# A change to a kernel

A Trainium2 kernel in raw Bass. Each change is traced through the code before it is run; then its result is given, and at the end why.

## The inputs

From the reference program:

~~~python
kernel_name = 'mk_gnn_ffn_d1_gnn_r8_6ed4af'
~~~

The reference program's inputs, by name, type and shape:

~~~text
x: float32 [6250, 256]
src: int32 [206250]
dst: int32 [206250]
L0_gnn_W: float32 [256, 256]
L0_gnn_a_src: float32 [8, 32]
L0_gnn_a_dst: float32 [8, 32]
L0_gnn_gamma: float32 [256]
L0_gnn_beta: float32 [256]
L0_ffn_gate_w: float32 [256, 16]
L0_ffn_gate_b: float32 [16]
L0_ffn_w1: float32 [16, 256, 512]
L0_ffn_b1: float32 [16, 512]
L0_ffn_w2: float32 [16, 512, 256]
L0_ffn_b2: float32 [16, 256]
L0_ffn_gamma: float32 [256]
L0_ffn_beta: float32 [256]
~~~

## The kernel

This version passes the check below. Parts that the changes do not touch are left out, as marked.

~~~python
from contextlib import ExitStack
import concourse.bass as bass
import numpy as np
from concourse import mybir
F32 = mybir.dt.float32
BF16 = mybir.dt.bfloat16
I32 = mybir.dt.int32
I16 = mybir.dt.int16
U32 = mybir.dt.uint32
ALU = mybir.AluOpType
ACT = mybir.ActivationFunctionType
AX = mybir.AxisListType
P = 128
N, D = 6250, 256
E = 206250
HEADS, HD = 8, 32
TILES = (N + P - 1) // P
LAST = N - (TILES - 1) * P
FULL = TILES - 1
ROW = D + 2 * HEADS
SUM = D + HEADS
PROJ = D + 2 * HEADS
GRP = 7
NGRP = TILES // GRP
CHUNKS = (E + P - 1) // P
CB = (CHUNKS + P - 1) // P
CFULL = E // P
CREST = E - CFULL * P
EPAD = CB * P * P
NODST = 9999.0
NEVER = 20000.0
WCH = 34
WIN = WCH * P
GROUPS = (9, 9, 8, 8)
GSTART = (0, 9, 18, 26)
GMAX = max(GROUPS)
NG = len(GROUPS)
SPLIT = 3
ROWSTEPS = 8
QUAD = 2
DEPTH = 3
LINKS = 26
SLOPE = 0.2
IBLK = 1024
SEGS = 2 * TILES + 1
MAXSTEPS = TILES * (CHUNKS + 1) + QUAD
IBLKS = MAXSTEPS // IBLK + 2
EPS = 1e-5
EXPERTS, FF = 16, 512
KD, KF = D // P, FF // P
CAP = (N + P - 1) // P * P + P
PADROWS = EXPERTS * CAP
PADFFN = PADROWS + 2 * P
MAXFFN = 2 * N // P + EXPERTS
FFN_BODY = 4
FFN_LAG = 3
FFN_AHEAD = 3
FFN_SPARE = FFN_LAG + FFN_BODY + FFN_AHEAD
DROWS = PADFFN + FFN_SPARE * P
FFN_LIST = 128
LIST_AT = 4 * EXPERTS
DUMP = 2 * TILES * P
FFN_TILES = MAXFFN + FFN_LAG + FFN_BODY
MINFFN = 2 * N // P
SAFE = 60.0
FAR = 1e30
class Chain:
    def __init__(self, eng, sem):
        self.eng, self.sem, self.n, self.base = eng, sem, 0, 0
    def __call__(self, ins):
        self.n += 1
        ins.then_inc(self.sem, 1)
        self.eng.wait_ge(self.sem, self.base + self.n)
    def loop(self, it, first, per):
        self.start, self.per = self.n, per
        self.base = (it - first) * per
    def end(self, passes):
        assert self.n == self.start + self.per, (self.n, self.start, self.per)
        self.n, self.base = self.start + self.per * passes, 0
class Norms:
    def __init__(self, sem):
        self.var_ready, self.std_ready, self.scale_ready = sem("var_ready"), sem("std_ready"), sem("scale_ready")
def build(nc, x, src, dst, W, a_src, a_dst, gamma, beta, gate_w, gate_b, w1, b1, w2, b2, fgamma, fbeta, out, stage=9):
    ctx = ExitStack()
    with ctx:
        def sb(name, shape, dt=F32):
            return ctx.enter_context(nc.sbuf_tensor(name, shape, dt))
# ... lines 88 to 114 left out
        with ExitStack() as graph:
            acc = graph.enter_context(nc.sbuf_tensor("acc", [P, TILES, SUM], F32))
            finish.acc = acc
            with ExitStack() as first_tile, ExitStack() as edge:
# ... lines 119 to 124 left out
                dst_split = esb("dst_split", [P, TILES, SPLIT, 2 * HEADS], BF16)
                lo_f = esb("lo_f", [P, TILES])
                lo_i = esb("lo_i", [P, TILES], I32)
                with ExitStack() as lists:
# ... lines 129 to 139 left out
                    stage1(nc, x, src, dst, W, a_src, a_dst, table, src_pad, dst_pad, dst_half, x_all, acc, ident,
                           node_iota, node_id, neg_first, mean_var, rstd, nmr, norms, raw_sc, lo_f, lo_i,
                           chunk_range, unsorted, y_rows, listing, zeroed, finish, step_no, ones, turn)
                    opening = Opening(nc, first_tile, src_pad, dst_pad, dst_half, table, ident, lo_i, neg_main)
                    stage2(nc, opening, node_id, step_no, ones, turn, ident, table, schedule, zeroed, raw_sc, dst_tab, lo_f, chunk_range, unsorted, neg_first,
# ... lines 145 to 176 left out
def stage1(nc, x, src, dst, W, a_src, a_dst, table, src_pad, dst_pad, dst_half, x_all, acc, ident, node_iota, node_id,
           neg_first, mean_var, rstd, nmr, norms, raw_sc, lo_f, lo_i, chunk_range, unsorted, y_rows,
           listing, zeroed, finish, step_no, ones_2, turn):
    with ExitStack() as ctx:
# ... lines 181 to 253 left out
        def _(sp):
# ... lines 255 to 279 left out
            sp.dma_start(x_all[0:LAST, FULL, :], x[FULL * P:N, :]).then_inc(x_in[NGRP - 1], 16)
# ... lines 281 to 296 left out
        def _(pool):
# ... lines 298 to 322 left out
            pool.memset(turn[:, TILES:TILES + 1], -float(FULL)).then_inc(consts, 1)
# ... lines 324 to 378 left out
        def _(dve):
            link = Chain(dve, dve_chain)
            dve.memset(x_all[:, FULL, :], 0.0).then_inc(cleared, 1)
# ... lines 382 to 429 left out
            def tiles_of_chunks():
                dve.tensor_tensor(over_a[:, :, :], per_chunk(chunk_max[:, :]), per_tile(tile_first[:, :]), ALU.is_ge)
                link(dve.tensor_scalar(span[:, :], tile_first[:, :], float(P - 1), None, ALU.add))
# ... lines 433 to 441 left out
            def first_edges():
# ... lines 443 to 447 left out
                link(dve.tensor_scalar(parts[0:TILES, 1:2], parts[0:TILES, 1:2], float(P - 1), None, ALU.min))
# ... lines 449 to 451 left out
            def edge_starts():
# ... lines 453 to 456 left out
                link(dve.scalar_tensor_tensor(lo_f[:, :], ps_b[:, 0:TILES], float(P), span[:, :], ALU.mult, ALU.add))
                link(dve.tensor_copy(lo_i[:, :], lo_f[:, :]))
# ... lines 459 to 563 left out
def stage2(nc, opening, node_id, step_no, ones, turn, ident, table, schedule, zeroed, raw_sc, dst_tab, lo_f, chunk_range, unsorted, neg_first, neg_main, counts,
           seg_max, finish, gamma, beta, gate_w, gate_b):
    with ExitStack() as ctx:
# ... lines 567 to 575 left out
        ends = sb("ends", [P, 2, TILES])
# ... lines 577 to 589 left out
        best = sb("best", [P, 2, HEADS])
        best_all = sb("best_all", [P, 2, HEADS])
        best_col = sb("best_col", [2 * HEADS, 1])
        best_diag = sb("best_diag", [2 * HEADS, 2 * HEADS])
        ps_best = ctx.enter_context(nc.psum_tensor("ps_best", [P, 512], F32))
        ps_edges = ctx.enter_context(nc.psum_tensor("ps_edges", [P, 512], F32))
        apart = sb("apart", [P, HEADS])
        wide = sb("wide", [P, 1])
        scores = sb("scores", [P, TILES, 2 * HEADS])
        dve_chain = sem("dve_chain2")
        best_ready = sem("best_ready")
        best_turned = sem("best_turned")
        main_ready = sem("main_ready")
        scores_ready = sem("scores_ready2")
        scores_out = sem("scores_out")
        counts_ready = sem("counts_ready")
        list_ready = sem("list_ready")
        list_out = sem("list_out")
        list_kept = sem("list_kept")
        block = ctx.enter_context(nc.Block(no_gpsimd_drain=True))
        @block.gpsimd
        def _(pool):
            pool.wait_ge(scores_out, 16)
            opening.gathers(pool, 0)
        @block.scalar
        def _(act):
            opening.cast(act)
            opening.sources(act, ps_edges)
            act.wait_ge(main_ready, 1)
            opening.relative(act, ps_edges)
            opening.rows(act)
        @block.tensor
        def _(pe):
            pe.wait_ge(best_ready, 1)
            pe.transpose(ps_best[0:2 * HEADS, 0:P], best[:, :, :].rearrange("p a h -> p (a h)"), ident[:, :]).then_inc(best_turned, 1)
            pe.wait_ge(best_ready, 2)
            pe.matmul(ps_best[:, P:P + 2 * HEADS], ones[0:2 * HEADS, :], best_diag[:, :], start=True, stop=True).then_inc(best_turned, 1)
            opening.edges_up(pe, ps_edges)
        @block.vector
        def _(dve):
            link = Chain(dve, dve_chain)
            dve.tensor_reduce(best[:, 0, :], src_sc.rearrange("p t h -> p h t"), AX.X, ALU.max)
            link(dve.tensor_reduce(best[:, 1, :], src_sc.rearrange("p t h -> p h t"), AX.X, ALU.min))
            dve.tensor_scalar(best[:, 1, :], best[:, 1, :], -1.0, None, ALU.mult).then_inc(best_ready, 1)
            dve.wait_ge(best_turned, 1)
            link(dve.tensor_reduce(best_col[:, :], ps_best[0:2 * HEADS, 0:P], AX.X, ALU.max))
            dve.tensor_scalar(best_diag[:, :], ident[0:2 * HEADS, 0:2 * HEADS], best_col[:, 0:1], None, ALU.mult).then_inc(best_ready, 1)
            dve.tensor_copy(ends[:, 1, 0:FULL], lo_f[:, 1:TILES])
            dve.memset(ends[:, 1, FULL:TILES], float(E))
            dve.tensor_scalar(sorted_f[:, :], unsorted[:, :], -1.0, 1.0, ALU.mult, ALU.add)
            dve.tensor_scalar(neg_main[:, :], neg_first[:, :], 1.0, None, ALU.mult)
            dve.tensor_scalar(opening.neg_id[:, :], node_id[:, :], -1.0, None, ALU.mult)
            link(dve.tensor_scalar(ends[:, 0, :], lo_f[:, :], float(WIN), None, ALU.add))
            dve.wait_ge(best_turned, 2)
            link(dve.tensor_copy(best_all[:, :, :].rearrange("p a h -> p (a h)"), ps_best[:, P:P + 2 * HEADS]))
            most = best_all[:, 0, :].unsqueeze(1).to_broadcast([P, TILES, HEADS])
            dve.tensor_tensor(dst_tab[:, :, 0:HEADS], raw_sc[:, :, HEADS:2 * HEADS], most, ALU.add)
            link(dve.tensor_tensor(scores[:, :, 0:HEADS], src_sc, most, ALU.subtract))
            dve.tensor_scalar(scores[:, :, HEADS:2 * HEADS], scores[:, :, 0:HEADS], SLOPE, None, ALU.mult).then_inc(scores_ready, 1)
            link(dve.scalar_tensor_tensor(neg_main[:, :], neg_main[:, :], 1.0, unsorted[:, 0:1].to_broadcast([P, TILES]),
                                          ALU.mult, ALU.add))
            dve.scalar_tensor_tensor(neg_main[:, :], unsorted[:, 0:1].to_broadcast([P, TILES]), NEVER, neg_main[:, :],
                                          ALU.mult, ALU.add).then_inc(main_ready, 1)
            link(dve.tensor_scalar(mixed[:, 0, :], chunk_range[:, 0, :], -float(P), 4096.0 * P, ALU.mult, ALU.add))
            link(dve.tensor_scalar(mixed[:, 1, :], chunk_range[:, 1, :], float(P), None, ALU.mult))
            link(dve.tensor_tensor(mixed[:, :, :], mixed[:, :, :], ends[:, :, :], ALU.subtract))
            link(dve.tensor_tensor(begin[:, TILES + 1:S], ends[:, 1, :], lo_f[:, :], ALU.subtract))
            link(dve.tensor_scalar(steps_f[:, TILES + 1:S], begin[:, TILES + 1:S], float(WIN), sorted_f[:, :], ALU.min, ALU.mult))
            link(dve.scalar_tensor_tensor(ends[:, :, :].rearrange("p a t -> p (a t)"), mixed[:, :, :].rearrange("p a t -> p (a t)"),
                                          unsorted[:, :], ends[:, :, :].rearrange("p a t -> p (a t)"), ALU.mult, ALU.add))
            link(dve.tensor_copy(begin[:, 0:TILES], ends[:, 0, :]))
            link(dve.tensor_tensor(steps_f[:, 0:TILES], ends[:, 1, :], ends[:, 0, :], ALU.subtract))
            dve.memset(begin[:, TILES:TILES + 1], float(E))
            link(dve.memset(steps_f[:, TILES:TILES + 1], float(QUAD * P)))
            link(dve.tensor_copy(begin[:, TILES + 1:S], lo_f[:, :]))
            link(dve.tensor_scalar(steps_f[:, :], steps_f[:, :], 0.0, float(P - 1), ALU.max, ALU.add))
            link(dve.tensor_copy(steps_i[:, :], steps_f[:, :]))
            link(dve.tensor_scalar(steps_i[:, :], steps_i[:, :], P.bit_length() - 1, None, ALU.arith_shift_right))
            link(dve.tensor_copy(steps_f[:, :], steps_i[:, :]))
            link(dve.memset(first[:, 0:1], 0.0))
            link(dve.tensor_tensor_scan(first[:, 1:B], ones[:, 0:S], steps_f[:, :], 0.0, ALU.mult, ALU.add))
            link(dve.scalar_tensor_tensor(key[:, 0:S], first[:, 0:S], -float(P), begin[:, :], ALU.mult, ALU.add))
            link(dve.tensor_scalar(key[:, S:B], first[:, S:B], -float(P), float(E), ALU.mult, ALU.add))
            link(dve.tensor_copy(delta[:, 0:1], key[:, 0:1]))
            link(dve.tensor_tensor(delta[:, 1:B], key[:, 1:B], key[:, 0:S], ALU.subtract))
            link(dve.tensor_tensor(apart[:, :], best_all[:, 0, :], best_all[:, 1, :], ALU.add))
            link(dve.tensor_reduce(wide[:, :], apart[:, :], AX.X, ALU.max))
            link(dve.tensor_scalar(wide[:, :], wide[:, :], SAFE, None, ALU.is_gt))
            link(dve.tensor_scalar(apart[:, :], apart[:, :], wide[:, :], -1.0, ALU.mult, ALU.mult))
            link(dve.tensor_copy(seg_max[:, :, :], apart[:, :].unsqueeze(1).to_broadcast([P, TILES, HEADS])))
            link(dve.tensor_tensor(blk_f[:, 2:3], first[:, S:B], wide[:, :], ALU.mult))
            link(dve.tensor_tensor(blk_f[:, 1:2], blk_f[:, 2:3], first[:, TILES + 1:TILES + 2], ALU.max))
            link(dve.tensor_scalar(blk_f[:, 1:2], blk_f[:, 1:2], float(IBLK + ROWSTEPS), None, ALU.add))
            link(dve.tensor_scalar(blk_f[:, 0:1], first[:, TILES:TILES + 1], float(QUAD - 1), float(QUAD), ALU.add, ALU.max))
            link(dve.tensor_scalar(blk_f[:, 2:3], blk_f[:, 2:3], float(QUAD - 1), None, ALU.add))
            link(dve.tensor_copy(counts[:, 0:3], blk_f[:, 0:3]))
            dve.tensor_scalar(counts[:, 0:1], counts[:, 0:1], QUAD.bit_length() - 1, None, ALU.arith_shift_right).then_inc(counts_ready, 1)
            dve.tensor_scalar(counts[:, 2:3], counts[:, 2:3], QUAD.bit_length() - 1, None, ALU.arith_shift_right).then_inc(counts_ready, 1)
            dve.tensor_scalar(counts[:, 1:2], counts[:, 1:2], 10, None, ALU.arith_shift_right).then_inc(counts_ready, 1)
            dve.wait_ge(counts_ready, 3)
            blocks = dve.value_load(counts[0:1, 1:2], min_val=1, max_val=IBLKS)
            def segments(v):
                return v.unsqueeze(1).to_broadcast([P, K, B])
            def steps(v):
                return v.unsqueeze(2).to_broadcast([P, K, B])
            with dve.Fori(0, blocks) as b:
# ... lines 696 to 699 left out
                link(dve.scalar_tensor_tensor(res[:, :], step_no[:, :], float(P), res[:, :], ALU.mult, ALU.add))
                link(dve.tensor_scalar(res_i[:, 0, :], res[:, :], float(E), None, ALU.min))
                link(dve.tensor_tensor(at[:, :, :], ge[:, :, :], segments(turn[:, :]), ALU.mult))
                link(dve.tensor_reduce(res[:, :], at[:, :, :], AX.X, ALU.add))
                link(dve.tensor_scalar(res_i[:, 1, :], res[:, :], float(TILES - 1), None, ALU.min))
                link(dve.tensor_scalar(step_no[:, :], step_no[:, :], float(IBLK), None, ALU.add))
# ... lines 706 to 724 left out
class Opening:
    def __init__(self, nc, ctx, src_pad, dst_pad, dst_half, table, ident, lo_i, neg_main):
# ... lines 727 to 732 left out
        self.gat = sb("gat", [P, WCH, ROW])
        self.idx = [sb(f"idx{g}", [P, GROUPS[g]], I32) for g in range(NG)]
        self.edges_i, self.edges_f = sb("edge_rows", [2 * WCH, P], I32), sb("edge_rows_f", [2 * WCH, P])
        self.rel = sb("rel", [P, WCH])
        self.dst_half = dst_half
        self.dst_row, self.hotT, self.neg_id = sb("dst_row", [P, WIN], I16), sb("hotT", [P, WIN], BF16), sb("neg_id", [P, TILES])
# ... lines 739 to 741 left out
        self.landed = [sem(f"landed{g}") for g in range(NG)]
    def edges(self, sp):
        lo = sp.value_load(self.lo_i[0:1, 0:1], min_val=0, max_val=E)
        for i, v in enumerate((self.src_pad, self.dst_pad)):
            sp.dma_start(self.edges_i[i * WCH:(i + 1) * WCH, :],
                         v[bass.ds(lo, WIN)].rearrange("(r e) -> r e", e=P)).then_inc(self.edges_in, 16)
        sp.dma_start(self.dst_row[:, :], self.dst_half[bass.ds(lo, WIN)].unsqueeze(0).to_broadcast([P, WIN])).then_inc(self.row_in, 16)
# ... lines 749 to 756 left out
    def edges_up(self, pe, bank):
        pe.wait_ge(self.cast_ready, 1)
        pe.transpose(bank[:, D:D + 2 * WCH], self.edges_f[:, :], self.ident[0:2 * WCH, 0:2 * WCH]).then_inc(self.turned_up, 1)
    def sources(self, act, bank):
        act.wait_ge(self.turned_up, 1)
        for g in range(NG):
            act.activation(self.idx[g][:, :], bank[:, D + GSTART[g]:D + GSTART[g] + GROUPS[g]], ACT.Copy).then_inc(self.idx_ready, 1)
    def relative(self, act, bank):
        act.activation(self.rel[:, :], bank[:, D + WCH:D + 2 * WCH], ACT.Identity,
                       bias=self.neg_main[:, 0:1]).then_inc(self.rel_ready, 1)
    def gathers(self, pool, g):
        pool.wait_ge(self.idx_ready, g + 1)
        for k in range(GROUPS[g]):
            pool.indirect_dma_start(self.gat[:, GSTART[g] + k, :], None, self.table,
                                    bass.IndirectOffsetOnAxis(ap=self.idx[g][:, k:k + 1], axis=0)).then_inc(self.landed[g], 16)
# ... lines 772 to 796 left out
def bounds(nc, opening, table, schedule, src_pad, dst_pad, ident, node_iota, neg_first, dst_tab, dst_split, counts, seg_max):
    with ExitStack() as ctx:
# ... lines 799 to 808 left out
        hot = sb("hot_b", [P, P])
# ... lines 810 to 819 left out
        landed = [sem(f"landed_b{k}") for k in range(QUAD)]
# ... lines 821 to 838 left out
        def _(pool):
            opening.gathers(pool, 1)
            steps = step_count(pool)
            with pool.If(steps > 0):
                with pool.Fori(0, steps) as it:
                    pool.wait_ge(each.edges_in, it * (32 * QUAD) + 32 * QUAD)
                    pool.sem_inc(pool_turn, 1)
                    for k in range(QUAD):
                        pool.indirect_dma_start(gat[:, k, :], None, table,
                                                bass.IndirectOffsetOnAxis(ap=each.src_i[:, k:k + 1], axis=0)).then_inc(landed[k], 16)
        @block.tensor
        def _(pe):
            steps = step_count(pe)
            with pe.If(steps > 0):
                pe.wait_ge(ones_ready, 1)
                with pe.Fori(0, steps) as it:
                    for k in range(QUAD):
                        n = it * QUAD + k + 1
                        pe.wait_ge(hot_ready, n)
                        pe.transpose(ps_hot[:, 0:P], hot[:, :], ident[:, :]).then_inc(hot_tr, 1)
# ... lines 859 to 865 left out
        def _(dve):
# ... lines 867 to 869 left out
            with dve.If(steps > 0):
                def heads(v):
                    return v.unsqueeze(1).to_broadcast([P, HEADS // 2, P])
                def step(it, k):
# ... lines 874 to 876 left out
                    dve.tensor_tensor(hot[:, :], node_iota[:, :], rel[:, 0:1].to_broadcast([P, P]),
# ... lines 878 to 880 left out
                    dve.wait_ge(landed[k], it * 16 + 16)
# ... lines 882 to 911 left out
def overflow(nc, opening, table, schedule, src_pad, dst_pad, acc, ident, node_iota, neg_first, dst_tab, counts):
    with ExitStack() as ctx:
# ... lines 914 to 922 left out
        hot = sb("hot_o", [P, P])
# ... lines 924 to 926 left out
        msg = sb("msg_o", [P, SUM])
        spare = sb("spare_o", [P, 2])
        ps_hot = pb("ps_hot_o", [P, 512])
        ps_look = pb("ps_look_o", [P, 512])
        ps_sum = pb("ps_sum_o", [P, 512])
        landed = [sem(f"landed_o{k}") for k in range(QUAD)]
# ... lines 933 to 935 left out
        look_done = sem("look_done_o")
# ... lines 937 to 939 left out
        sum_done = sem("sum_done_o")
# ... lines 941 to 950 left out
        def _(pool):
            opening.gathers(pool, 2)
            with pool.Fori(0, step_count(pool)) as it:
                pool.wait_ge(each.edges_in, it * (32 * QUAD) + 32 * QUAD)
                pool.sem_inc(pool_turn, 1)
                for k in range(QUAD):
                    pool.indirect_dma_start(gat[:, k, :], None, table,
                                            bass.IndirectOffsetOnAxis(ap=each.src_i[:, k:k + 1], axis=0)).then_inc(landed[k], 16)
            opening.gathers(pool, 3)
        @block.scalar
        def _(act):
            act.preload_act_table(ACT.Exp)
            with act.Fori(0, step_count(act)) as it:
                for k in range(QUAD):
                    act.wait_ge(score_ready, it * QUAD + k + 1)
                    act.activation(msg[:, D:SUM], score[:, :], ACT.Exp).then_inc(weight_ready, 1)
        @block.tensor
        def _(pe):
            def step(it, k):
# ... lines 970 to 972 left out
                pe.transpose(ps_hot[:, 0:P], hot[:, :], ident[:, :]).then_inc(hot_tr, 1)
                pe.wait_ge(hotT_ready, n)
                pe.matmul(ps_look[:, 0:2 * HEADS], hotT[:, :], one(dst_tab[:, bass.ds(tile, 1), :]),
                          start=True, stop=True).then_inc(look_done, 1)
                pe.wait_ge(msg_ready, n)
                pe.matmul(ps_sum[:, 0:SUM], hot[:, :], msg[:, :], start=True, stop=True).then_inc(sum_done, 1)
# ... lines 979 to 982 left out
        def _(dve):
            link = Chain(dve, dve_chain)
            def step(it, k):
# ... lines 986 to 988 left out
                dve.tensor_tensor(hot[:, :], node_iota[:, :], rel[:, 0:1].to_broadcast([P, P]),
# ... lines 990 to 992 left out
                dve.wait_ge(look_done, n)
                dve.wait_ge(landed[k], it * 16 + 16)
                link(dve.tensor_tensor(both[:, :], gat[:, k, D:ROW], ps_look[:, 0:2 * HEADS], ALU.add))
                dve.tensor_tensor(score[:, :], both[:, 0:HEADS], both[:, HEADS:2 * HEADS], ALU.max).then_inc(score_ready, 1)
                dve.wait_ge(weight_ready, n)
                dve.tensor_tensor(msg[:, 0:D].rearrange("p (h d) -> p h d", d=HD),
                                  gat[:, k, 0:D].rearrange("p (h d) -> p h d", d=HD),
                                  msg[:, D:SUM].unsqueeze(2).to_broadcast([P, HEADS, HD]), ALU.mult).then_inc(msg_ready, 1)
                dve.wait_ge(sum_done, n)
                to = one(acc[:, bass.ds(tile, 1), :])
                link(dve.tensor_tensor(to, to, ps_sum[:, 0:SUM], ALU.add))
# ... lines 1004 to 1009 left out
def stage3(nc, opening, table, src_pad, dst_pad, dst_half, finish, node_iota, node_id, neg_main, dst_split, lo_i):
    with ExitStack() as ctx:
# ... lines 1012 to 1019 left out
        hot = sb("hot", [P, 2, GMAX, P])
        score = sb("score", [P, 2, GMAX, HEADS])
        both = sb("both", [P, GMAX, 2 * HEADS])
        msg = sb("msg", [P, 2, GMAX, SUM])
        ps_look = [pb(f"ps_look{i}", [P, 512]) for i in range(2)]
        ps_sum = pb("ps_sum", [P, 512])
# ... lines 1026 to 1033 left out
        edges_in, cast_ready, turned_up = opening.edges_in, opening.cast_ready, opening.turned_up
        idx_ready, landed, rel_ready = opening.idx_ready, opening.landed, opening.rel_ready
        row_in, apart_ready, hotT_ready = opening.row_in, opening.apart_ready, opening.hotT_ready
        pool_turn = sem("pool_turn")
        sp_turn = sem("sp_turn")
        hot_ready = sem("hot_ready")
        look_done = sem("look_done")
        look_read = sem("look_read")
        both_ready = sem("both_ready")
        score_ready = sem("score_ready")
        weight_ready = sem("weight_ready")
        msg_ready = sem("msg_ready")
        sum_done, added = finish.sum_done, finish.added
        dve_chain = sem("dve_chain3")
        block = ctx.enter_context(nc.Block())
        def over_tiles(eng, body, link=None):
            for t in range(DEPTH):
                body(t, t == 0, t)
            with eng.Fori(DEPTH, FULL) as it:
                if link:
                    link.loop(it, DEPTH, LINKS)
                body(it, False, DEPTH)
            if link:
                link.end(FULL - DEPTH)
            body(FULL, False, DEPTH, True)
        @block.sync
        def _(sp):
            def window(t):
                return sp.value_load(lo_i[0:1, bass.ds(t, 1)], min_val=0, max_val=E)
            def edges(t):
                lo = window(t)
                sp.wait_ge(cast_ready, t)
                sp.sem_inc(sp_turn, 1)
                for i, v in enumerate((src_pad, dst_pad)):
                    sp.dma_start(edges_i[i * WCH:(i + 1) * WCH, :],
                                 v[bass.ds(lo, WIN)].rearrange("(r e) -> r e", e=P)).then_inc(edges_in, 16)
            def tile(t, head, old, last=False):
                if not head:
                    lo = window(t)
                    sp.wait_ge(hotT_ready, t)
                    sp.sem_inc(sp_turn, 1)
                    sp.dma_start(dst_row[:, :], dst_half[bass.ds(lo, WIN)].unsqueeze(0).to_broadcast([P, WIN])).then_inc(row_in, 16)
                if not last:
                    edges(t + 1)
                if old >= 3:
                    finish.record(sp, t - 3, sp_turn)
            over_tiles(sp, tile)
        @block.gpsimd
        def _(pool):
            def tile(t, head, old, last=False):
                if head:
                    return
                for g in range(NG):
                    pool.wait_ge(idx_ready, t * NG + g + 1)
                    pool.sem_inc(pool_turn, 1)
                    pool.wait_ge(msg_ready, (t - 1) * NG + g + 1)
# ... lines 1090 to 1096 stand in the diff
            over_tiles(pool, tile)
        @block.scalar
        def _(act):
            act.preload_act_table(ACT.Exp)
            def rows(t):
                act.wait_ge(row_in, t * 16 + 16)
                act.wait_ge(look_done, t * NG)
                act.activation(hotT[:, :], dst_row[:, :], ACT.Abs, bias=neg_id[:, bass.ds(t, 1)]).then_inc(apart_ready, 1)
                act.wait_ge(apart_ready, t + 1)
                act.activation(hotT[:, :], hotT[:, :], ACT.Relu, bias=1.0, scale=-1.0).then_inc(hotT_ready, 1)
            def cast(t):
                act.wait_ge(edges_in, t * 32 + 32)
                act.wait_ge(turned_up, t)
                act.activation(edges_f[:, :], edges_i[:, :], ACT.Copy).then_inc(cast_ready, 1)
            def sources(t, g):
                act.wait_ge(turned_up, t + 1)
                act.wait_ge(landed[g], t * (16 * GROUPS[g]))
                act.activation(idx[g][:, :], ps_t[:, D + GSTART[g]:D + GSTART[g] + GROUPS[g]], ACT.Copy).then_inc(idx_ready, 1)
            def relative(t):
                act.wait_ge(hot_ready, t * NG)
                act.activation(rel[:, :], ps_t[:, D + WCH:D + 2 * WCH], ACT.Identity,
                               bias=neg_main[:, bass.ds(t, 1)]).then_inc(rel_ready, 1)
            def tile(t, head, old, last=False):
                if not last:
                    cast(t + 1)
                if old >= 1:
                    finish.norm_inner(act, t - 1)
                if old >= 2:
                    finish.root_outer(act, t - 2)
                    act.preload_act_table(ACT.Exp)
                for g in range(NG):
                    m, n = g % 2, GROUPS[g]
                    if g == 1 and old >= 1:
                        finish.root_inner(act, t - 1)
                        act.preload_act_table(ACT.Exp)
                    if g == 1 and old >= 2:
                        finish.norm_outer(act, t - 2)
                        finish.turned(act, t - 2, ps_t)
                    if g == 2 and old >= 1:
                        finish.centre(act, t - 1)
                        finish.lower(act, t - 1)
                    if g == 2 and old >= 2:
                        finish.odds(act, t - 2)
                    if g == NG - 1 and not last:
                        rows(t + 1)
                    act.wait_ge(score_ready, t * NG + g + 1)
                    if not (head and g < 2):
                        act.wait_ge(sum_done, t * NG + (g - 1))
                    act.activation(weight[:, m, 0:n, :], score[:, m, 0:n, :], ACT.Exp).then_inc(weight_ready, 1)
                    act.activation(msg[:, m, 0:n, D:SUM], score[:, m, 0:n, :], ACT.Exp).then_inc(denom_ready, 1)
                    if not last:
                        sources(t + 1, g)
                if not last:
                    relative(t + 1)
            over_tiles(act, tile)
            finish.norm_inner(act, FULL)
        @block.tensor
        def _(pe):
            by_chunk = hotT[:, :].rearrange("n (j p) -> n j p", p=P)
            def edges_up(t):
                pe.wait_ge(cast_ready, t + 1)
                pe.wait_ge(rel_ready, t)
                pe.transpose(ps_t[:, D:D + 2 * WCH], edges_f[:, :],
                             finish.ident[0:2 * WCH, 0:2 * WCH]).then_inc(turned_up, 1)
            def look(t, g, head):
                n, m = GROUPS[g], g % 2
                if g == 0:
                    pe.wait_ge(hotT_ready, t + 1)
                if not (head and g < 2):
                    pe.wait_ge(look_read, t * NG + (g - 1))
                for k in range(n):
                    last = pe.matmul(ps_look[m][:, k * SPLIT * 2 * HEADS:(k + 1) * SPLIT * 2 * HEADS],
                                     by_chunk[:, GSTART[g] + k, :],
                                     dst_split[:, bass.ds(t, 1), :, :].rearrange("p t c h -> p (t c h)"),
                                     start=True, stop=True)
                last.then_inc(look_done, 1)
            def total(t, g, head):
                n, m = GROUPS[g], g % 2
                pe.wait_ge(hot_ready, t * NG + g + 1)
                pe.wait_ge(msg_ready, t * NG + g + 1)
                pe.wait_ge(denom_ready, t * NG + g + 1)
                if g == 0 and not head:
                    pe.wait_ge(added, t)
                for k in range(n):
                    last = pe.matmul(ps_sum[:, 0:SUM], hot[:, m, k, :], msg[:, m, k, :],
                                     start=(g == 0 and k == 0), stop=(g == NG - 1 and k == n - 1))
                last.then_inc(sum_done, 1)
            def tile(t, head, old, last=False):
                if not last:
                    edges_up(t + 1)
                for g in range(NG):
                    if g < NG - 1:
                        look(t, g + 1, head)
                    elif not last:
                        look(t + 1, 0, False)
                    if g == 1 and old >= 2:
                        finish.vote(pe, t - 2, ps_route)
                    total(t, g, head)
                    if g == 0 and old >= 2:
                        finish.turn(pe, t - 2, ps_t)
                    if g == 1 and old >= 2:
                        finish.ranks(pe, t - 2, ps_route)
                    if g == 2 and old >= 2:
                        finish.fill(pe, t - 2, ps_route)
            pe.wait_ge(finish.gate_in, 32)
            look(0, 0, True)
            over_tiles(pe, tile)
        @block.vector
        def _(dve):
            def group(t, g, head):
                n, m, j = GROUPS[g], g % 2, GSTART[g]
                early = head and g < 2
                dve.wait_ge(look_done, t * NG + g + 1)
                dve.tensor_reduce(looked[:, 0:n, :], ps_look[m][:, 0:n * SPLIT * 2 * HEADS].rearrange(
                    "p (j c h) -> p j h c", c=SPLIT, h=2 * HEADS), AX.X, ALU.add).then_inc(look_read, 1)
                dve.wait_ge(landed[g], (t + 1) * (16 * n))
                dve.wait_ge(look_read, t * NG + g + 1)
                dve.tensor_tensor(both[:, 0:n, :], gat[:, j:j + n, D:ROW], looked[:, 0:n, :], ALU.add).then_inc(both_ready, 1)
                dve.wait_ge(both_ready, t * NG + g + 1)
                dve.tensor_reduce(score[:, m, 0:n, :], both[:, 0:n, :].rearrange("p j (c h) -> p j h c", h=HEADS),
                                  AX.X, ALU.max).then_inc(score_ready, 1)
                if not early:
                    dve.wait_ge(sum_done, t * NG + (g - 1))
                if g == 0:
                    dve.wait_ge(rel_ready, t + 1)
                dve.tensor_tensor(hot[:, m, 0:n, :], iota.unsqueeze(1).to_broadcast([P, n, P]),
                                  rel[:, j:j + n].unsqueeze(2).to_broadcast([P, n, P]), ALU.is_equal).then_inc(hot_ready, 1)
                dve.wait_ge(weight_ready, t * NG + g + 1)
                dve.tensor_tensor(msg[:, m, 0:n, 0:D].rearrange("p j (h d) -> p j h d", d=HD),
                                  gat[:, j:j + n, 0:D].rearrange("p j (h d) -> p j h d", d=HD),
                                  weight[:, m, 0:n, :].unsqueeze(3).to_broadcast([P, n, HEADS, HD]),
                                  ALU.mult).then_inc(msg_ready, 1)
            def tile(t, head, old, last=False):
                if old >= 1:
                    finish.close(dve, t - 1, ps_sum)
                for g in range(NG):
                    group(t, g, head)
                    if g == 0 and old >= 2:
                        finish.scale_outer(dve, link, t - 2)
                    if g == 0 and old >= 1:
                        finish.average(dve, link, t - 1)
                    if g == 1 and old >= 1:
                        finish.scale_inner(dve, link, t - 1)
                    if g == 1 and old >= 2:
                        finish.choose(dve, link, t - 2, ps_route)
                    if g == 1 and old >= 1:
                        finish.lift(dve, link, t - 1)
                    if g == 2 and old >= 1:
                        finish.join(dve, link, t - 1)
                    if g == 2 and old >= 2:
                        finish.place(dve, link, t - 2, ps_route, iota)
                    if g == NG - 1 and old >= 2:
                        finish.hand_over(dve, t - 2, ps_route)
            link = Chain(dve, dve_chain)
            dve.tensor_copy(iota, node_iota[:, :]).then_inc(iota_ready, 1)
            dve.wait_ge(iota_ready, 1)
            finish.affine(dve, link, ps_affine)
            over_tiles(dve, tile, link)
            finish.close(dve, FULL, ps_sum)
            finish.average(dve, link, FULL)
def spread_tiles(v, n=GRP):
    return v.unsqueeze(1).to_broadcast([P, n, D])
def group_stats(dve, link, source, stats, mv, spare, mean_var, it):
    dve.memset(spare[:, 1:2], 0.0)
    for k in range(GRP):
        last = dve.bn_stats(stats[:, k, :], source(k))
    link(last)
    dve.memset(spare[:, 1:2], 0.0)
    for k in range(GRP):
        last = dve.bn_aggr(mv[:, k, :], stats[:, k, :])
    link(last)
    link(dve.tensor_copy(mean_var[:, bass.ds(it * GRP, GRP), :], mv[:, :, :]))
def one4(v):
    return v.rearrange("p a b c -> p (a b) c")
def one(v):
    return v.rearrange("p a d -> p (a d)")
class Finish:
    def __init__(self, nc, ctx, x_all, ident, rstd, nmr, gates, gw, gb, y_rows, lists):
        def sb(name, shape, dt=F32):
            return ctx.enter_context(nc.sbuf_tensor(name, shape, dt))
        def sem(name):
            return ctx.enter_context(nc.semaphore(name))
        self.x_all, self.acc, self.ident, self.rstd, self.nmr = x_all, None, ident, rstd, nmr
        self.gates, self.gw, self.gb, self.y_rows, self.lists = gates, gw, gb, y_rows, lists
        self.gam_sb, self.bet_sb = sb("gam", [P, D]), sb("bet", [P, D])
        self.xn, self.num, self.z, self.low = sb("xn_f", [P, D]), sb("num", [P, SUM]), sb("z", [P, D]), sb("low", [P, D])
        self.y, self.yT = sb("y", [P, D]), sb("yT", [P, D])
        self.rden = sb("rden", [P, HEADS])
# ... lines 1285 to 1290 left out
        self.ones_sq, self.before = sb("ones_sq", [P, P], BF16), sb("before", [P, P], BF16)
# ... lines 1292 to 1305 left out
        self.sum_done, self.added = sem("sum_done"), sem("added")
# ... lines 1307 to 1316 left out
    def constants(self, pool):
# ... lines 1318 to 1333 left out
        pool.affine_select(out=self.valid[:, FULL:TILES], in_=self.valid[:, FULL:TILES], compare_op=ALU.is_gt, fill=0.0,
                           base=LAST, pattern=[[0, 1]], channel_multiplier=-1).then_inc(self.ready, 1)
        pool.affine_select(out=self.ids[:, FULL, :], in_=self.ids[:, FULL, :], compare_op=ALU.is_gt, fill=0.0, base=LAST,
# ... lines 1337 to 1349 left out
    def close(self, dve, a, ps_sum):
        dve.wait_ge(self.sum_done, a * NG + NG)
        dve.tensor_tensor(self.num[:, :], one(self.acc[:, bass.ds(a, 1), :]), ps_sum[:, 0:SUM], ALU.add).then_inc(self.added, 1)
    def average(self, dve, link, a):
# ... lines 1354 to 1356 left out
        link(dve.tensor_scalar(self.rden[:, :], self.num[:, D:SUM], 1e-30, None, ALU.max))
# ... lines 1358 to 1444 left out
    def scatter(self, pool, a, n):
        m = LAST if a == FULL else P
# ... lines 1447 to 1524 left out
def last_tiles(nc, finish, base, taken, w1, w2, b1, w1_sb, w2_sb, b1T, w_in, b1_in, list_constants):
    with ExitStack() as ctx:
# ... lines 1527 to 1536 left out
        a, b = FULL - 1, FULL
# ... lines 1538 to 1588 left out
def stage5(nc, lists, taken, ident, put_all, get_all, expert_l, passes_i, tile_of, region, lane, spare_id, consts,
           w1, w2, w1_sb, w2_sb, w_in):
    with ExitStack() as ctx:
# ... lines 1592 to 1602 left out
        ends = sb("ends5", [P, X1])
# ... lines 1604 to 1635 left out
        def _(dve):
            link = Chain(dve, dve_chain)
            link(dve.tensor_scalar(need[:, :], taken[:, :], float(P - 1), None, ALU.add))
# ... lines 1639 to 1645 left out
            link(dve.scalar_tensor_tensor(key[:, :], begin[:, :], -float(P), region[:, :], ALU.mult, ALU.add))
            link(dve.tensor_scalar(key[:, EXPERTS:X1], key[:, EXPERTS:X1], float(PADFFN - PADROWS), None, ALU.add))
            dve.memset(ends[:, EXPERTS:X1], 0.0)
            link(dve.scalar_tensor_tensor(ends[:, 0:EXPERTS], begin[:, 0:EXPERTS], float(P), taken[:, :], ALU.mult, ALU.add))
            for c, v in enumerate((key, ends)):
# ... lines 1651 to 1656 left out
            dve.tensor_scalar(row_i[:, :], row_f[:, :], float(DROWS // P - 1), None, ALU.min).then_inc(steps, 1)
            link(dve.scalar_tensor_tensor(held[:, :], tile_of[:, :], -float(P), found[:, 1:2], ALU.mult, ALU.add))
            link(dve.tensor_reduce(owner[:, :], mine[:, 1:X1], AX.X, ALU.add))
            dve.tensor_scalar(owner[:, :], owner[:, :], float(EXPERTS - 1), None, ALU.min).then_inc(steps, 1)
            dve.memset(expert_l[:, 0:4], 0)
            link(dve.tensor_scalar(passes_f[:, :], begin[:, EXPERTS:X1], float(FFN_LAG + FFN_BODY - 1), None, ALU.add))
            link(dve.tensor_copy(passes_i[:, 0:1], passes_f[:, :]))
            link(dve.tensor_scalar(passes_i[:, 0:1], passes_i[:, 0:1], FFN_BODY.bit_length() - 1, None, ALU.arith_shift_right))
            link(dve.tensor_scalar(passes_i[:, 1:2], passes_i[:, 0:1], float(FFN_BODY), -float(FFN_LAG), ALU.mult, ALU.add))
# ... lines 1666 to 1674 left out
def stage6(nc, b1T, b1_in, b2, w1, w2, w1_sb, w2_sb, w_in, y_rows, chosen, ident, put_all, get_all, expert_l, passes_i):
    with ExitStack() as ctx:
# ... lines 1677 to 1725 left out
        def _(pool):
            passes = pass_count(pool)
            delivered = pool.value_load(passes_i[0:1, 1:2], min_val=3 * B - FFN_LAG, max_val=MAXPASS * B - FFN_LAG)
            def fetch(s, i, head):
                pool.wait_ge(get_ready, i + 1)
                if not head:
# ... lines 1732 to 1758 left out
        def _(act):
# ... lines 1760 to 1764 left out
            def step(k, i, head):
                s = k % 2
                act.wait_ge(x_tr, i + 1)
                if not (head and i < 2):
                    act.wait_ge(h_done, i - 1)
                act.activation(xT[:, s, :], ps_x[s][:, 0:D], ACT.Copy).then_inc(xT_ready, 1)
                if not (head and i < 2):
                    e = expert(act, i, 2)
                    if not (head and i < 4):
# ... lines 1774 to 1778 left out
                if not (head and i < 1):
                    e = expert(act, i, 1)
                    if not (head and i < 5):
# ... lines 1782 to 1792 left out
        def _(pe):
            passes = pass_count(pe)
            def step(k, i, head):
                s, o = k % 2, 1 - k % 2
                pe.wait_ge(x_in[k], 16 * (i // B + 1) if head else (i - k) * (16 // B) + 16)
                if not (head and i < 2):
# ... lines 1799 to 1802 left out
                if not (head and i < 1):
                    pe.wait_ge(w1_ready, i)
                    pe.wait_ge(xT_ready, i)
                    if not (head and i < 3):
# ... lines 1807 to 1812 left out
                if not (head and i < 3):
                    e = expert(pe, i, 3)
                    pe.wait_ge(hT_ready, i - 2)
                    if not (head and i < 5):
# ... lines 1817 to 1828 left out
        def _(dve):
# ... lines 1830 to 1832 left out
            def step(k, i, head):
                s, o = k % 2, 1 - k % 2
                if not (head and i < 2):
# ... lines 1836 to 1839 left out
                if not (head and i < 1):
                    dve.wait_ge(x_tr, i)
                sources((k + FFN_AHEAD) % B, i + FFN_AHEAD)
                if not (head and i < 3):
                    if not (head and i < 5):
                        dve.wait_ge(o_out, (i - 4) * 16)
                    dve.tensor_copy(put_at[:, (k - 3) % B:(k - 3) % B + 1], put_all[:, bass.ds(i - 3, 1)]).then_inc(put_ready, 1)
                    dve.wait_ge(b2_in[(k - 3) % B], 16 * ((i - 3) // B + 1) if head else (i - 3 - (k - 3) % B) * (16 // B) + 16)
# ... lines 1848 to 1856 left out
def stage7(nc, fgamma, fbeta, chosen, out, x_all, ident, rstd, nmr, gates):
    with ExitStack() as ctx:
# ... lines 1859 to 1987 left out
        def _(sp):
            def rows_of(t0, t1):
                return chosen[2 * t0 * P:2 * t1 * P, :].rearrange("(t p c) d -> p t (c d)", p=P, c=2)
            def load(g):
# ... lines 1992 to 2001 left out
                if g == NGRP - 1:
                    sp.dma_start(back[0:LAST, g % 2, GRP - 1, :, :].rearrange("p c d -> p (c d)"),
                                 chosen[2 * FULL * P:2 * N, :].rearrange("(p c) d -> p (c d)", c=2)).then_inc(came[g % 2], 16)
# ... lines 2005 to 2011 left out
        def _(pool):
# ... lines 2013 to 2019 left out
            pool.dma_start(out[FULL * P:N, :], normed[0:LAST, last, GRP - 1, :]).then_inc(out_sent[last], 16)
# ... lines 2021 to 2037 left out
~~~

## The check

Each version is built for the chip and then run in the instruction-level simulator with its race detector on. The run must end, and the outputs must be finite and agree with the reference within bounds. A version can fail by a data race, a semaphore race, a deadlock, NaN or inf, wrong values, a read of memory that it has not written, or a refusal by the build. The simulator fills memory that was never written with NaN and refuses most reads of bytes that still belong to an earlier tile. The race detector takes semaphore waits and drains, with what follows from them, as order. Queue order serves between TensorE's matmuls and transposes, except in the row-tile case below; on another engine it does not order a compute instruction's write after an earlier compute instruction's read, whatever the distance. It also counts as data races, when nothing orders them, two engines on one PSUM bank and 32-partition quadrant, reads included; two matmuls from different row tiles of one tiling mode into one bank and quadrant; and two Pool instructions in which different Q7 cores both read or both write the same 16 partitions, the cores being counted from each operand's start partition. A wait on an engine's compute instruction covers its earlier compute instructions. Most reads of SBUF or PSUM bytes last written under another tensor's name are refused, padding included.

## Change 1, to the kernel above

~~~diff
--- before.py
+++ after.py
@@ -1090,7 +1090,7 @@
                     pool.sem_inc(pool_turn, 1)
                     for k in range(GROUPS[g]):
                         if k == GROUPS[g] // 2:
-                            pool.wait_ge(sum_done, (t - 1) * NG + g + 1)
+                            pool.wait_ge(landed[g], t * (16 * GROUPS[g]) + 16 * (GROUPS[g] // 2 - 1))
                             pool.sem_inc(pool_turn, 1)
                         pool.indirect_dma_start(gat[:, GSTART[g] + k, :], None, table,
                                                 bass.IndirectOffsetOnAxis(ap=idx[g][:, k:k + 1], axis=0)).then_inc(landed[g], 16)
~~~

### Trace

1. The diff has one hunk, in `stage3`, Pool queue, inside `for k in range(GROUPS[g])` at `k == GROUPS[g] // 2`. The wait on `sum_done` for `(t - 1) * NG + g + 1` becomes a wait on `landed[g]` for `t * (16 * GROUPS[g]) + 16 * (GROUPS[g] // 2 - 1)`. The `sem_inc(pool_turn, 1)` and the gathers into `gat` stay. No buffer, shape or index alters.

2. Which accesses leaned on the removed wait? A gather of tile t writes `gat[:, GSTART[g] + k, :]`. The earlier readers are the DVE add into `both` and the DVE product into `msg`, both of tile t-1, group g. The product carries `.then_inc(msg_ready, 1)`. Pool waits `msg_ready` for `(t - 1) * NG + g + 1` before the k loop. For t=1, g=0 that is 1, the first product. It covers the earlier add on the same engine. The PE sum reads `hot` and `msg`, not `gat`, so the write after read on `gat` remains closed.

3. Does the `idx[g]` order depend on it? Pool waits `idx_ready` for `t * NG + g + 1` before reading `idx[g]`. ACT rewrites `idx[g]` in `sources(t + 1, g)` only after `landed[g]` reaches `(t + 1) * (16 * GROUPS[g])`, which is every gather of tiles 0 to t. That closes the offset tile without `sum_done`.

4. Can the new wait starve? `opening.gathers` issues tile 0: groups 0 to 3 give 144, 144, 128 and 128 in their `landed` semaphores. At t=1, g=0, Pool issues k=0,1,2,3 and the count can reach 144+64=208. The wait at k=4 asks for 144+48=192. For g=2, n=8, four more gathers allow 128+64=192 and the wait asks for 128+48=176. At t=3, g=0, the base is 432, the wait 480, reachable 496. At t=48 the base is 6912, the wait 6960, reachable 6976. Every target is below what has been issued, and the gathers wait for nothing further, so no deadlock follows.

5. Are the older increments settled at that point? Pool passed `msg_ready` of tile t-1, and DVE had waited `landed[g]` for `(t - 1 + 1) * (16 * n)` before its add. So the base `t * 16 * n` is complete and ordered. Only the four gathers of this tile are outstanding.

6. Which increments bring the count from 144 to 192? Four indirect DMAs on one semaphore are in flight: k=0,1,2,3, each worth 16, with no wait between them. The target is three times 16. Completions of k=0,1,2 meet it, and so do those of k=1,2,3 or any other three. The increments even come from separate engines: the Trainium skill (DMA: Bandwidth & Descriptors) says each of up to 16 engines posts its own +1 and that a wait can pass before the earlier DMA has landed because a later one's increments fill the count. It also says DMAs on one queue are not ordered in completion. Issue order from Pool therefore does not pick the three.

7. Does the passing code already have such a partial wait among the printed lines? `landed[g]` is waited for by DVE at `(t + 1) * (16 * n)` and by ACT at a whole multiple of `16 * GROUPS[g]`. In both cases the next tile's gathers are held behind `msg_ready` or `idx_ready`, so all the outstanding increments are needed. `each.edges_in` is waited for at whole steps of `32 * QUAD`, and in `bounds` and `overflow` each k has its own `landed[k]`. Among these waits the new target is the only one below the number outstanding.

8. Does it matter that nothing reads the landed data after the new wait? Data order does not rest on it, because DVE takes the full count before reading. The values would stay right. The check, however, names a wait that different increments can meet as a fault in itself, irrespective of use.

9. Weighing: `gat` and `idx` keep their orders, the counts can all be reached, and values do not alter. The remaining fault is the wait at 192 with 208 outstanding at tile 1, group 0, present on every schedule and repeated for all groups. The forecast is a semaphore race on `landed[g]`. The doubt left is whether the detector treats completions of one Pool queue as ordered.

Verdict before the run: it fails with a semaphore race (chance of passing: 17 in 100).

### Result

The version failed with a semaphore race.

~~~text
SemaphoreRace: Pool (I-3056) waits for semaphore $186 landed0 >= 192, which can be met by Pool (I-3045) (incremented it to 160), Pool (I-3048) (incremented it to 176), Pool (I-3051) (incremented it to 192) and also by Pool (I-3048) (incremented it to 176), Pool (I-3051) (incremented it to 192), Pool (I-3054) (incremented it to 208): on hardware the wait may pass after either.
~~~

## Trying a fix

Step 6 found this fault. I-3056 is Pool's wait on `landed0` at tile 1, group 0; I-3045, I-3048, I-3051 and I-3054 are its four gathers in flight. The target 192 counts three of them, so the wait needs all four, 208.

~~~diff
--- before.py
+++ after.py
@@ -1091,5 +1091,5 @@
                     for k in range(GROUPS[g]):
                         if k == GROUPS[g] // 2:
-                            pool.wait_ge(landed[g], t * (16 * GROUPS[g]) + 16 * (GROUPS[g] // 2 - 1))
+                            pool.wait_ge(landed[g], t * (16 * GROUPS[g]) + 16 * (GROUPS[g] // 2))
                             pool.sem_inc(pool_turn, 1)
                         pool.indirect_dma_start(gat[:, GSTART[g] + k, :], None, table,
~~~

The target becomes 208 at tile 1, group 0, and equals what has been issued before the wait for every group, since all of them issue four gathers first. All increments are needed, and later ones follow the wait in Pool's queue. The gathers depend on nothing later, so it cannot starve. `msg_ready` still guards `gat`. The remaining risk is an order in a left-out line that leaned on the removed `sum_done` wait. Chance of passing: 93 in 100.

The patched version passed the check.

The run confirms that full target 208 at tile 1, group 0 is free of the race and reachable, and that no left-out line needed the removed `sum_done` wait for order; the patched version was not run on a chip. The patch cures the fault and keeps the wait on `landed[g]`. It gives up the overlap of the one gather's worth of increments that could still be outstanding. The printed waits show no other place to mend.

## Why change 1 failed

The deciding rule comes from the message and the check: a wait must not be open to different sets of increments. The Trainium skill on DMA, cited in step 6, gives the hardware ground.

Before the change the wait was on `sum_done`, which the last PE matmul of each group raises. Those matmuls complete in program order, so each target had one set of increments.

By the printed code a chip would not be harmed (not run). Nothing reads gathered data on the strength of this wait: DVE waits for the group's full count, and reuse of `gat` is held by `msg_ready`. An early pass only releases the remaining gathers sooner.

The trace in hindsight. The forecast was right. Step 6 decided it, and step 5 supplied the settled base of 144. The recounted values hold: 192 of 208 at tile 1 and 6960 of 6976 at tile 48 for group 0, and 176 of 192 for group 2 at tile 1. The doubt in step 9, whether completions on one Pool queue count as ordered, is settled by the message: they do not. Step 8, that values would stay right, was not shown by the failing run but follows from the full-count DVE wait. The patched version passed with the same half-way wait raised by 16.

To carry over. When a wait is added in the middle of a run of DMAs that share one semaphore, compare its target with the base plus everything already issued. If the target is lower, different completions can meet it, even where no data depends on the wait, unless every increment beyond the target is ordered after those that it counts, as when those DMAs were issued behind an earlier full wait. The same holds for an increment from another queue that is ordered neither after the wait nor after the counted increments.
